# A change to a kernel

A Trainium2 kernel in raw Bass. Each change is traced through the code before it is run; then its result is given, and at the end why.

## The inputs

From the reference program:

~~~python
kernel_name = 'mk_gnn_ffn_d1_gnn_r32_7790d2'
~~~

The reference program's inputs, by name, type and shape:

~~~text
x: float32 [3125, 256]
src: int32 [50000]
dst: int32 [50000]
edge_attr_4: float32 [50000, 4]
edge_attr_8: float32 [50000, 8]
node_vec1: float32 [3125, 1]
L0_gnn_W_sc0: float32 [64, 64]
L0_gnn_W_sc1: float32 [64, 64]
L0_gnn_W_lin1_0: float32 [64, 64]
L0_gnn_W_lin1_1: float32 [64, 64]
L0_gnn_fc_w0: float32 [8, 64]
L0_gnn_fc_w1: float32 [64, 256]
L0_gnn_W_lin2_0: float32 [128, 64]
L0_gnn_W_lin2_1: float32 [128, 64]
L0_ffn_Wr: float32 [256, 8]
L0_ffn_W1s: float32 [256, 1024]
L0_ffn_b1s: float32 [1024]
L0_ffn_W2s: float32 [1024, 256]
L0_ffn_b2s: float32 [256]
L0_ffn_W1p: float32 [8, 256, 1024]
L0_ffn_b1p: float32 [8, 1024]
L0_ffn_W2p: float32 [8, 1024, 256]
L0_ffn_b2p: float32 [8, 256]
~~~

## The kernel

This version passes the check below. Parts that the changes do not touch are left out, as marked.

~~~python
from contextlib import ExitStack
import numpy as np
import concourse.bass as bass
from concourse import mybir
ALU = mybir.AluOpType
ACT = mybir.ActivationFunctionType
F32 = mybir.dt.float32
F32R = mybir.dt.float32r
I32 = mybir.dt.int32
AX_X = mybir.AxisListType.X
P = 128
NODES, FEAT, EDGES = 3125, 256, 50000
MUL, NB, RN, NUM_NEIGH = 64, 8, 64, 16.0
HID, EXPERTS = 1024, 8
# ... lines 15 to 19 left out
C = 4
STEP = C * P
T = -(-EDGES // STEP)
# ... lines 23 to 34 left out
KC = FEAT // P
FC = HID // P
SH = GROUP * P
SHH = SH // 2
WW = KC * HID + FC * FEAT
assert NG * GROUP == NT and T % 2 == 0 and T // 2 >= TILES + 1
C_S = float(np.float32(np.sin(np.pi / 8.0)))
C_X = float(np.float32(np.cos(np.pi / 8.0)))
INV_M = 1.0 / float(np.sqrt(MUL))
OUT_SCALE = C_X / float(np.sqrt(2 * MUL)) / float(np.sqrt(NUM_NEIGH)) / float(np.sqrt(RN))
# ... lines 45 to 47 left out
def gnn_moe_kernel(nc, x, src_t, dst_t, dst_w, sh_t, ele_t, z_t, w_sc0, w_sc1, w_l0, w_l1, fc0, fc1, w_20, w_21,
# ... lines 49 to 57 left out
    with ExitStack() as whole:
# ... lines 59 to 68 left out
        raw = keep("x_raw", [P, WW])
        whi0 = keep("x_whi0", [P, WW], F32R)
        wlo0 = keep("x_wlo0", [P, WW], F32R)
# ... lines 72 to 74 left out
        w_in, whi_done, wlo_done = (whole.enter_context(nc.semaphore(n)) for n in ("w_in", "whi_done", "wlo_done"))
        with ExitStack() as graph:
# ... lines 77 to 81 left out
            with ExitStack() as edges:
# ... lines 83 to 86 left out
                src_sb = ekeep("src_sb", [P, T, C], I32)
                dst_all = ekeep("dst_all", [P, T, C])
                w0 = ekeep("w0", [2 * NB, P])
                fc_w = ekeep("fc_w", [P, 4, MUL])
# ... lines 91 to 101 left out
def node_block(nc, v):
# ... lines 103 to 108 left out
    assert NG % 2 == 1
    with ExitStack() as ctx:
        def sb(name, shape, dt=F32):
            return ctx.enter_context(nc.sbuf_tensor(name, shape, dt))
# ... lines 113 to 120 left out
        wpair = sb("wpair", [P, 2, 4 * MUL])
# ... lines 122 to 137 left out
        dst_ti = sb("dst_ti", [P, T, C], I32)
# ... lines 139 to 155 left out
        def _(sp):
# ... lines 157 to 168 left out
            for n, column in enumerate((1, 0, 3, 2)):
                sp.dma_start(fc_w[:, n, :], v["fc1"][:, MUL * column:MUL * (column + 1)]).then_inc(fc_in, 16)
            sp.wait_ge(fczero, 1)
            sp.wait_ge(pool_step, 2)
            for half in range(2):
                sp.dma_start(w0[NB * half:NB * (half + 1), MUL * half:MUL * (half + 1)], v["fc0"][0:NB, 0:MUL]
# ... lines 175 to 204 left out
        def _(dve):
            link = chain_of(dve, dve_step)
            def normalize(g, tile):
# ... lines 208 to 220 left out
                for j in range(GROUP):
                    dve.wait_ge(turned, g * GROUP + j + 1)
                    row = x_sb[:, at(tile + j), :].rearrange("p o f -> p (o f)")
                    nc.vector.tensor_scalar(xn[:, j, 0:MUL], row[:, 0:MUL], mv[:, j, 0:1], rstd[:, j:j + 1],
                                            ALU.subtract, ALU.mult)
                    nc.vector.tensor_scalar(xn[:, j, MUL:].rearrange("p (c u) -> p u c", c=3),
                                            row[:, MUL:].rearrange("p (u c) -> p u c", c=3),
# ... lines 228 to 238 left out
            with dve.Fori(0, NG - 1) as h:
# ... lines 240 to 252 left out
        def _(act):
# ... lines 254 to 257 left out
            for pair in range(2):
                for half, (lin, own) in enumerate([(w_l0, w_sc0), (w_l1, w_sc1)] if pair == 0
                                                  else [(w_l1, w_sc1)] * 2):
                    rows = slice(MUL * half, MUL * half + MUL)
                    act.dma_start(wpair[rows, pair, MUL * half:MUL * half + MUL], lin).then_inc(w_in, 16)
                    act.dma_start(wpair[rows, pair, 2 * MUL + MUL * half:3 * MUL + MUL * half], own
                                  ).then_inc(w_in, 16)
            def square_root(g):
                act.wait_ge(aggr_done, g + 1)
                nc.scalar.activation(root[:], mv[:, :, 1], ACT.Sqrt, bias=eps[:]).then_inc(root_done, 1)
            def copy_columns(g, q, j):
                t, i = g * GROUP + j, (q + j) % 2
                act.wait_ge(turned, t + 1 + GROUP)
                act.wait_ge(mixed, t + 1)
                nc.scalar.activation(xT[:, i, :], psT[i][:, 0:FEAT], ACT.Copy).then_inc(xT_ready, 1)
            def copy_rows(g, q, j):
                t, i = g * GROUP + j, (q + j) % 2
                act.wait_ge(mixed, t + 1 + 2)
                pair = psH[i][:, :].rearrange("p (a k w) -> p a k w", a=2, k=2)
                nc.scalar.activation(x_sb[:, at(t), :].rearrange("p o (a w) -> p (o a) w", a=2), pair[:, :, 0, :],
                                     ACT.Copy, scale=zi[:, at(t)]).then_inc(h_ready, 1)
                nc.scalar.activation(s_sb[:, at(t), :].rearrange("p o (a w) -> p (o a) w", a=2), pair[:, :, 1, :],
                                     ACT.Copy, scale=zs[:, at(t)]).then_inc(s_ready, 1)
            def group(h, q, more):
                g = h * 2 + q
                for j in range(GROUP):
                    if j + 1 < GROUP:
                        copy_columns(g, q, j + 1)
                    elif more:
                        copy_columns(g + 1, 1 - q, 0)
                    copy_rows(g, q, j)
                    if j == 1 and more:
                        square_root(g + 1)
                first = act.snap(g * GROUP) if more else g * GROUP
                act.wait_ge(h_ready, (g + 1) * GROUP)
                act.dma_start(h_tab.rearrange("(t p) f -> p t f", p=P)[:, at(first, GROUP), :],
                              x_sb[:, at(first, GROUP), :]).then_inc(h_out, 16)
            square_root(0)
            act.wait_ge(zscaled, 1)
            act.sem_inc(xT_ready, 2)
            act.sem_inc(s_ready, 2)
            copy_columns(0, 0, 0)
            with act.Fori(0, NG // 2) as h:
                for q in range(2):
                    group(h, q, True)
            group(NG // 2, 0, False)
            act.wait_ge(h_out, 16 * NG)
        @block.tensor
        def _(pe):
            pe.sem_inc(turned, GROUP)
            pe.sem_inc(mixed, 2)
            pe.wait_ge(consts, 1)
            pe.wait_ge(pool_step, 5)
            pe.wait_ge(w_in, 16 * 8)
            def turn(g, q, j):
                t, i = g * GROUP + j, (q + j) % 2
                pe.wait_ge(xn_ready, t + 1)
                pe.wait_ge(xT_ready, t + 1)
                for a in range(2):
                    ins = nc.tensor.transpose(psT[i][:, P * a:P * a + P], xn[:, j, P * a:P * a + P], ident[:])
                ins.then_inc(turned, 1)
            def mix(g, q, j):
                t, i = g * GROUP + j, (q + j) % 2
                pe.wait_ge(xT_ready, t + 1 + 2)
                pe.wait_ge(s_ready, t + 1)
                for a in range(2):
                    ins = nc.tensor.matmul(psH[i][:, 4 * MUL * a:4 * MUL * (a + 1)],
                                           xT[:, i, P * a:P * a + P], wpair[:, a, :], start=True, stop=True)
                ins.then_inc(mixed, 1)
            def group(g, q, more):
                for j in range(GROUP):
                    if j + 1 < GROUP:
                        turn(g, q, j + 1)
                    elif more:
                        turn(g + 1, 1 - q, 0)
                    mix(g, q, j)
            turn(0, 0, 0)
            with pe.Fori(0, NG // 2) as h:
                for q in range(2):
                    group(h * 2 + q, q, True)
            group(NG - 1, 0, False)
def edge_block(nc, v):
    src_sb, dst_all, w0, fc_w = v["src_sb"], v["dst_all"], v["w0"], v["fc_w"]
    raw, w_in, iota_row = v["raw"], v["w_in"], v["iota_row"]
# ... lines 342 to 349 stand in the diff
        def pb(name):
            return ctx.enter_context(nc.psum_tensor(name, [P, 512], F32))
        def sem(name):
            return ctx.enter_context(nc.semaphore(name))
        key = sb("key", [P, T, C])
        window = sb("window", [P, T])
        row_t = sb("row_t", [1, T])
        low_row = sb("low_row", [1, T], I32)
# ... lines 358 to 364 stand in the diff
        blank = sb("blank", [P, ROW])
        warm = sb("e_warm", [P, 1])
        psE = [pb(f"psE{i}") for i in range(2)]
        psW = [ctx.enter_context(nc.psum_tensor(f"psW{i}", [P, C, 4, MUL], F32)) for i in range(2)]
        psY = [pb(f"psY{i}") for i in range(2)]
        z_out, all_blank = sem("z_out"), sem("all_blank")
        dve_step, pool_step, blank_set = sem("edve_step"), sem("epool_step"), sem("blank_set")
        e_in = [sem(f"ee_in{i}") for i in range(2)]
        sh_in = [sem(f"sh_in{i}") for i in range(2)]
        row_in = [sem(f"row_in{i}") for i in range(RING)]
        hid_done, silu_done = sem("hid_done"), sem("silu_done")
        w_done, prod_done, hot_done = sem("w_done"), sem("prod_done"), sem("hot_done")
        hots_done, seg_done, y_done = sem("hots_done"), sem("seg_done"), sem("y_done")
        gather_turn = sem("gather_turn")
        block = ctx.enter_context(nc.Block())
        @block.sync
        def _(sp):
            sp.wait_ge(blank_set, 1)
            sp.dma_start(out[NPAD:NPAD + P, :], blank[:, 0:FEAT]).then_inc(z_out, 16)
            R = sp.value_load(rounds_i[0:1, 0:1], min_val=1, max_val=NCOL // SPAN)
            with sp.Fori(0, R) as r:
                with sp.Fori(0, T // 2) as k:
                    for p in range(2):
                        t = k * 2 + p
                        first_edge = sp.snap(t * STEP)
                        sp.wait_ge(hid_done, r * T + t + 1)
                        for half in range(2):
                            sp.dma_start(e_st[p][NB * half:NB * (half + 1), :],
                                         ele_t[:, at(first_edge + PART * half, PART)]).then_inc(e_in[p], 16)
                        first_sh = sp.snap(t * (4 * C))
                        sp.wait_ge(hots_done, r * T + t + 1)
                        sp.dma_start(sh_st[p][:], sh_t[:, at(first_sh, 4 * C)]).then_inc(sh_in[p], 16)
                    first_slot = sp.snap(k * TOK)
                    sp.dma_start(slots_d[at(first_slot, TOK), :].rearrange("(n p) f -> p n f", p=P),
                                 blank[:].unsqueeze(1).to_broadcast([P, SUB, ROW])).then_inc(z_out, 16)
            load_weights(sp, raw, v["w1"], v["w2"], 0, w_in)
            sp.wait_ge(z_out, 16 + R * (16 * (T // 2)))
            sp.sem_inc(all_blank, 1)
            sp.wait_ge(w_in, 32)
        @block.gpsimd
        def _(pool):
            link = chain_of(pool, pool_step)
            link(pool.memset(blank[:], 0.0))
            link(pool.iota(blank[:, FEAT:FEAT + 1].bitcast(I32), [[0, 1]], base=NPAD, channel_multiplier=1))
# ... lines 409 to 416 stand in the diff
                    for c in range(C):
                        pool.indirect_dma_start(
                            out=rows[t % RING][:, c, :, :].rearrange("p a u -> p (a u)"), out_offset=None, in_=h_tab,
                            in_offset=bass.IndirectOffsetOnAxis(ap=src_sb[:, t, c:c + 1], axis=0),
                        ).then_inc(row_in[t % RING], 16)
        @block.scalar
        def _(act):
            R = act.value_load(rounds_i[0:1, 0:1], min_val=1, max_val=NCOL // SPAN)
            def silu(r, j, p):
                act.wait_ge(hid_done, r * T + j + 1 + 2)
                act.wait_ge(w_done, r * T + j + 1)
                nc.scalar.activation(hid[p][:], psE[p][:, 0:PART], ACT.Silu,
                                     scale=1.0 / float(np.sqrt(NB))).then_inc(silu_done, 1)
            def scale_hot(r, k, j, p):
                act.wait_ge(sh_in[p], 16 * (r * (T // 2) + k + 1))
                act.wait_ge(hot_done, r * T + j + 1)
                act.wait_ge(seg_done, r * T + j + 1)
                for c in range(C):
                    for n in range(4):
                        ins = nc.scalar.activation(hots[p][:, c, n, :], hot[p][:, c, :], ACT.Copy,
                                                   scale=sh_st[p][:, 4 * c + n:4 * c + n + 1])
                ins.then_inc(hots_done, 1)
            nc.scalar.activation(warm[:], iota_row[:, 0:1], ACT.Silu)
            act.sem_inc(silu_done, 2)
            act.sem_inc(hots_done, 2)
            with act.Fori(0, R) as r:
                silu(r, 0, 0)
                silu(r, 1, 1)
                scale_hot(r, 0, 0, 0)
                with act.Fori(0, T // 2 - 1) as k:
                    silu(r, k * 2 + 2, 0)
                    scale_hot(r, k, k * 2 + 1, 1)
                    silu(r, k * 2 + 3, 1)
                    scale_hot(r, k + 1, k * 2 + 2, 0)
                scale_hot(r, T // 2 - 1, T - 1, 1)
        @block.vector
        def _(dve):
            link = chain_of(dve, dve_step)
            link(nc.vector.tensor_copy(window[:], first_node[:]))
            setup_links = 1
            dve.sem_inc(prod_done, 2 * RING)
            dve.sem_inc(y_done, 2)
            R = dve.value_load(rounds_i[0:1, 0:1], min_val=1, max_val=NCOL // SPAN)
            def one_hot(r, j, p):
                dve.wait_ge(hots_done, r * T + j + 1)
                nc.vector.tensor_tensor(hot[p][:], iota_row[:, 0:SPAN].unsqueeze(1).to_broadcast([P, C, SPAN]),
                                        key[:, at(j), :].rearrange("p o c -> p (o c)").unsqueeze(2).to_broadcast([P, C, SPAN]),
                                        ALU.is_equal).then_inc(hot_done, 1)
# ... lines 465 to 471 stand in the diff
                nc.vector.tensor_tensor(out_p[:, :, 0, :], w[:, :, 0, :], x[:, :, 0, :], ALU.mult).then_inc(prod_done, 1)
                nc.vector.tensor_tensor(out_p[:, :, 4::2, :], w[:, :, 3:4, :].to_broadcast([P, C, 3, MUL]),
                                        x[:, :, 1:4, :], ALU.mult)
                nc.vector.tensor_tensor(out_p[:, :, 5::2, :], w[:, :, 1:2, :].to_broadcast([P, C, 2, MUL]),
                                        x[:, :, 0:1, :].to_broadcast([P, C, 2, MUL]), ALU.mult).then_inc(prod_done, 1)
            def add_y(r, j, p):
                low = dve.value_load(low_row[0:1, at(j)], min_val=0, max_val=NPAD)
                dve.wait_ge(seg_done, r * T + j + 1 + 2)
                dve.wait_ge(y_done, r * T + j + 2)
                acc = yT[:, :, at(low, SPAN)]
                nc.vector.tensor_tensor(acc, acc, psY[p][:, 0:REG * SPAN].rearrange("p (g n) -> p g n", g=REG), ALU.add
                                        ).then_inc(y_done, 1)
            with dve.Fori(0, R) as r:
                base = setup_links + r * 4
                n = [0]
                def step(ins):
                    n[0] += 1
                    ins.then_inc(dve_step, 1)
                    dve.wait_ge(dve_step, base + n[0])
                step(nc.vector.tensor_tensor(key[:], dst_all[:], window[:].unsqueeze(2).to_broadcast([P, T, C]),
                                             ALU.subtract))
                step(nc.vector.tensor_scalar(row_t[:], window[0:1, :], float(NPAD), None, ALU.min))
                step(nc.vector.tensor_copy(low_row[:], row_t[:]))
                step(nc.vector.tensor_scalar(window[:], window[:], float(SPAN), None, ALU.add))
                one_hot(r, 0, 0)
                one_hot(r, 1, 1)
                products(r, 0, 0, 0, 0)
# ... lines 499 to 514 stand in the diff
        def _(pe):
            R = pe.value_load(rounds_i[0:1, 0:1], min_val=1, max_val=NCOL // SPAN)
            pe.sem_inc(hid_done, 2)
            pe.sem_inc(w_done, 2)
            pe.sem_inc(seg_done, 2)
            def hidden(r, k, j, p):
                pe.wait_ge(e_in[p], 32 * (r * (T // 2) + k + 1))
                pe.wait_ge(silu_done, r * T + j + 1)
                nc.tensor.matmul(psE[p][:, 0:PART], w0[:], e_st[p][:], start=True, stop=True
                                 ).then_inc(hid_done, 1)
            def radial(r, j, p):
                pe.wait_ge(silu_done, r * T + j + 1 + 2)
                pe.wait_ge(prod_done, (r * T + j) * 2 + 2 * RING - 2)
                for c in (0, 2, 1, 3):
                    part = slice(MUL * (c // 2), MUL * (c // 2) + MUL)
                    ins = nc.tensor.matmul(psW[p][:, c, :, :],
                                           hid[p][part, P * (c % 2):P * (c % 2) + P],
                                           fc_w[part, :, :], start=True, stop=True)
                ins.then_inc(w_done, 1)
            def segment(r, j, p):
                pe.wait_ge(hots_done, r * T + j + 1 + 2)
                pe.wait_ge(y_done, r * T + j + 1)
                y = psY[p][:, 0:REG * SPAN].rearrange("p (g n) -> p g n", g=REG)
                pe.wait_ge(prod_done, (r * T + j) * 2 + 1 + 2 * RING)
                for c in range(C):
                    for g in range(2):
                        nc.tensor.matmul(y[:, g, :], prod[p][:, c, 2 * g:2 * g + 2, :].rearrange("p a u -> p (a u)"),
                                         hots[p][:, c, 0, :], start=(c == 0 and g == 0), stop=(c == C - 1),
                                         skip_group_check=True)
                pe.wait_ge(prod_done, (r * T + j) * 2 + 2 + 2 * RING)
                for c in range(C):
                    for n, first in enumerate((4, 5, 7)):
                        ins = nc.tensor.matmul(y[:, 2 + n, :],
                                               prod[p][:, c, first:first + 2, :].rearrange("p a u -> p (a u)"),
                                               hots[p][:, c, n + 1, :], start=False, stop=(c == C - 1),
                                               skip_group_check=True)
                ins.then_inc(seg_done, 1)
            with pe.Fori(0, R) as r:
                hidden(r, 0, 0, 0)
                hidden(r, 0, 1, 1)
                radial(r, 0, 0)
                with pe.Fori(0, T // 2 - 1) as k:
                    for p in range(2):
                        t = k * 2 + p
                        hidden(r, k + 1, t + 2, p)
                        radial(r, t + 1, 1 - p)
                        segment(r, t, p)
                radial(r, T - 1, 1)
                segment(r, T - 2, 0)
                segment(r, T - 1, 1)
def update_block(nc, v):
    s_sb, yT, zo, ident, logits = v["s_sb"], v["yT"], v["zo"], v["ident"], v["logits"]
    xnew_d, xn_d, xT_d = v["xnew_d"], v["xn_d"], v["xT_d"]
    raw, whi0, wlo0, whi_done, wlo_done = v["raw"], v["whi0"], v["wlo0"], v["whi_done"], v["wlo_done"]
    WP = WW // (NG - 1)
    assert NG % 2 == 1 and WP * (NG - 1) == WW
    with ExitStack() as ctx:
        def sb(name, shape, dt=F32):
            return ctx.enter_context(nc.sbuf_tensor(name, shape, dt))
        def pb(name):
            return ctx.enter_context(nc.psum_tensor(name, [P, 512], F32))
        def sem(name):
            return ctx.enter_context(nc.semaphore(name))
        w2 = sb("u_w2", [P, REG, 2, MUL])
        wr = sb("u_wr", [P, KC, EXPERTS])
        eps = sb("u_eps", [P, 1])
        warm = sb("u_warm", [P, 1])
        x_sb = sb("u_x", [P, NT, FEAT])
        gnn = sb("u_gnn", [P, GROUP, FEAT])
        stats = sb("u_stats", [P, GROUP, 6])
        mv = sb("u_mv", [P, GROUP, 2])
        root = sb("u_root", [P, GROUP])
        rstd = sb("u_rstd", [P, GROUP])
        xn = sb("u_xn", [P, GROUP, FEAT])
        xT = sb("u_xT", [P, 2, KC, P])
        scoresT = sb("u_scoresT", [EXPERTS, 2, P])
        xhi = [v["cols_hi"], sb("u_xhi1", [P, KC, SH], F32R)]
        xlo = [v["cols_lo"], sb("u_xlo1", [P, KC, SH], F32R)]
        psO = [pb(f"u_psO{i}") for i in range(2)]
        psX = [pb(f"u_psX{i}") for i in range(2)]
# ... lines 595 to 609 left out
        def _(sp):
            top, bottom = slice(0, MUL), slice(MUL, P)
            w_a, w_d = v["w_20"][0:MUL, :], v["w_20"][MUL:2 * MUL, :]
            w_b, w_c = v["w_21"][0:MUL, :], v["w_21"][MUL:2 * MUL, :]
# ... lines 614 to 643 left out
            with sp.Fori(0, NG // 2) as h:
# ... lines 645 to 654 left out
        def _(dve):
            nc.vector.memset(eps[:], EPS)
            dve.wait_ge(w_in, 16 * 11)
            nc.vector.tensor_scalar(w2[0:MUL, 2, 0, :], w2[0:MUL, 2, 0, :], INV_SQRT3, None, ALU.mult)
            nc.vector.tensor_scalar(w2[MUL:P, 3:REG, 0, :], w2[MUL:P, 3:REG, 0, :], INV_SQRT3, None, ALU.mult
# ... lines 660 to 669 left out
            def residual(g, j):
# ... lines 671 to 675 left out
                nc.vector.tensor_tensor(row[:, 0:MUL], row[:, 0:MUL], gnn[:, j, 0:MUL], ALU.add)
                cols = row[:, MUL:].rearrange("p (u c) -> p u c", c=3)
                nc.vector.tensor_tensor(cols, cols, gnn[:, j, MUL:].rearrange("p (c u) -> p u c", c=3),
# ... lines 679 to 685 left out
            def normalize(g, first_group):
# ... lines 687 to 701 left out
                if not first_group:
                    dve.wait_ge(whi_part, g)
                    part = at((g - 1) * WP, WP)
                    nc.vector.tensor_tensor(wlo0[:, part], raw[:, part], whi0[:, part].bitcast(F32), ALU.subtract
# ... lines 706 to 721 left out
            with dve.Fori(0, NG // 2) as h:
# ... lines 723 to 729 left out
        def _(act):
# ... lines 731 to 760 left out
            with act.Fori(0, NG // 2) as h:
# ... lines 762 to 779 left out
        def _(pe):
            pe.sem_inc(scored, 2)
            pe.sem_inc(scores_turned, 2)
            def mix(g, q, j):
                t, i = g * GROUP + j, (q + j) % 2
                pe.wait_ge(gnn_done, t + 1)
                o = psO[i][:, 0:FEAT].rearrange("p (c u) -> p c u", u=MUL)
# ... lines 787 to 840 left out
    top = sb("r_top", [P, NT])
# ... lines 842 to 855 left out
    need = sb("r_need", [P, E])
# ... lines 857 to 937 left out
def expert_blocks(nc, v):
    with ExitStack() as ctx:
        def sb(name, shape, dt=F32):
            return ctx.enter_context(nc.sbuf_tensor(name, shape, dt))
        whi = [v["whi0"], sb("x_whi1", [P, WW], F32R)]
        wlo = [v["wlo0"], sb("x_wlo1", [P, WW], F32R)]
# ... lines 944 to 963 left out
def shared_block(nc, v):
# ... lines 965 to 967 left out
    with ExitStack() as ctx:
        def sb(name, shape, dt=F32):
            return ctx.enter_context(nc.sbuf_tensor(name, shape, dt))
# ... lines 971 to 996 left out
        row_in = [sem(f"s_row_in{j}") for j in range(GROUP)]
# ... lines 998 to 1007 left out
        WP = WW // (NG - 1)
        UP = 2 * FC
        @block.sync
        def _(sp):
            def load_rows(turn, group):
                first = [sp.snap((group * GROUP + j) * P) if turn is not None else (group * GROUP + j) * P
                         for j in range(GROUP)]
                for j in range(GROUP):
                    if turn is not None:
                        sp.wait_ge(row_free, turn * GROUP + j + 1)
                    for k in range(2):
                        sp.dma_start(row[j][k][:, 0:FEAT], xn_d[at(first[j], P), :]).then_inc(row_in[j], 16)
# ... lines 1020 to 1042 left out
            with sp.Fori(1, NG - 1) as h:
# ... lines 1044 to 1061 left out
        def _(pool):
# ... lines 1063 to 1067 left out
            def send(g, group):
# ... lines 1069 to 1076 left out
                for j in range(GROUP):
                    pool.wait_ge(pos_staged, g * GROUP + j + 1)
                    pool.wait_ge(row_in[j], 32 * (g + 1))
# ... lines 1080 to 1088 left out
            with pool.Fori(0, NG - 1) as h:
                send(h + 1, h)
        @block.scalar
        def _(act):
# ... lines 1093 to 1113 left out
            with act.Fori(0, NG - 1) as h:
# ... lines 1115 to 1122 left out
        def _(dve):
# ... lines 1124 to 1181 left out
            with dve.Fori(0, NG - 1) as h:
# ... lines 1183 to 1196 left out
        def _(pe):
# ... lines 1198 to 1223 left out
            with pe.Fori(0, NG - 1) as h:
# ... lines 1225 to 1230 left out
def routed_block(nc, v):
    raw, whi, wlo, b1_sb, b2_sb = v["raw"], v["whi"], v["wlo"], v["b1_sb"], v["b2_sb"]
    w1, w2, out, slots_d, ident, counts_i = (v[k] for k in ("w1", "w2", "out", "slots_d", "ident", "counts_i"))
    with ExitStack() as ctx:
        def sb(name, shape, dt=F32):
            return ctx.enter_context(nc.sbuf_tensor(name, shape, dt))
# ... lines 1237 to 1240 left out
        rows = v["slot_tile"]
# ... lines 1242 to 1265 left out
        def experts(eng, expert):
# ... lines 1267 to 1270 left out
            with eng.Fori(0, EXPERTS // 2 - 1) as pair:
# ... lines 1272 to 1275 left out
        def further(eng, n, first, tile):
            with eng.Fori(2, n) as i:
# ... lines 1278 to 1288 left out
        def _(sp):
            def load_rows(s):
                first_row = sp.snap((s + 1) * TOK)
                sp.wait_ge(meta_done, s + 1)
                sp.dma_start(rows[:], slots_d[at(first_row, TOK), :].rearrange("(m p) f -> p m f", p=P)
# ... lines 1294 to 1353 left out
        def _(dve):
# ... lines 1355 to 1362 left out
            nc.vector.tensor_copy(meta[:], rows[:, :, FEAT:ROW].bitcast(I32)).then_inc(meta_done, 1)
# ... lines 1364 to 1370 left out
            def tile(s, after=None, pieces=0):
# ... lines 1372 to 1390 left out
                nc.vector.tensor_copy(meta[:], rows[:, :, FEAT:ROW].bitcast(I32)).then_inc(meta_done, 1)
# ... lines 1392 to 1406 left out
        def _(pe):
            pe.sem_inc(down_done, SUB)
            def turn(s):
                pe.wait_ge(rows_in, (s + 1) * 16)
                for k in range(KC):
                    for m in range(SUB):
                        ins = nc.tensor.transpose(psX[:, TOK * k + P * m:TOK * k + P * m + P],
                                                  rows[:, m, P * k:P * k + P], ident[:])
                ins.then_inc(turned, 1)
            turn(0)
# ... lines 1417 to 1422 left out
            def tile(s, h):
# ... lines 1424 to 1429 left out
                for f in range(FC):
# ... lines 1431 to 1433 left out
                    if f == FC // 2:
                        pe.wait_ge(xf_done, s + 1)
                        turn(s + 1)
# ... lines 1437 to 1442 left out
def kernel(**inputs):
# ... lines 1444 to 1446 left out
    def rows(m, n, mode="constant"):
        return np.pad(m, [(0, n - m.shape[0])] + [(0, 0)] * (m.ndim - 1), mode=mode)
    src = rows(a["src"], EPAD, "edge").reshape(T * C, P).T
    dst = rows(a["dst"], EPAD, "edge")
    sh = rows(a["edge_attr_4"], EPAD).reshape(T, C, P, 4).transpose(2, 0, 1, 3).reshape(P, T * C * 4)
    fc1 = a["L0_gnn_fc_w1"]
    columns = [fc1[:, MUL * k:MUL * (k + 1)] for k in (1, 0, 3, 2)]
    b1 = np.concatenate([a["L0_ffn_b1s"][None], a["L0_ffn_b1p"]]).reshape(EXPERTS + 1, FC, P).transpose(2, 0, 1)
    arrays = {
        "x": rows(a["x"], NPAD),
        "src_t": src,
        "dst_t": dst.reshape(T * C, P).T,
        "dst_w": dst.reshape(T, STEP),
        "sh_t": sh,
        "ele_t": rows(a["edge_attr_8"], EPAD).T,
        "z_t": rows(a["node_vec1"], NPAD).reshape(NT, P).T,
# ... lines 1463 to 1486 left out
~~~

## The check

Each version is built for the chip and then run in the instruction-level simulator with its race detector on. The run must end, and the outputs must be finite and agree with the reference within bounds. A version can fail by a data race, a semaphore race, a deadlock, NaN or inf, wrong values, a read of memory that it has not written, or a refusal by the build. The simulator fills memory that was never written with NaN and refuses most reads of bytes that still belong to an earlier tile.

## Change 1, to the kernel above

~~~diff
--- before.py
+++ after.py
@@ -342,8 +342,10 @@
     first_node, rounds_i, yT = v["first_node"], v["rounds_i"], v["yT"]
     h_tab, ele_t, sh_t, slots_d, out = v["h_tab"], v["ele_t"], v["sh_t"], v["slots_d"], v["out"]
     PART = STEP // 2
-    RING = 4
-    USES = [len(range(i, T, RING)) for i in range(RING)]
+    RING = 7
+    USES = T // RING
+    TURN = 2 * RING
+    assert T % TURN == 0
     with ExitStack() as ctx:
         def sb(name, shape, dt=F32):
             return ctx.enter_context(nc.sbuf_tensor(name, shape, dt))
@@ -358,7 +360,10 @@
         e_st = [sb(f"e_st{i}", [2 * NB, PART]) for i in range(2)]
         sh_st = [sb(f"sh_st{i}", [P, 4 * C]) for i in range(2)]
         hid = [sb(f"hid{i}", [P, PART]) for i in range(2)]
-        rows = [sb(f"rows{i}", [P, C, 4, MUL]) for i in range(RING)]
+        LENT = WW // (C * FEAT)
+        rows = [v["wlo0"][:, C * FEAT * i:C * FEAT * (i + 1)].bitcast(F32).rearrange("p (c a u) -> p c a u", c=C, a=4)
+                for i in range(LENT)]
+        rows += [sb(f"rows{i}", [P, C, 4, MUL])[:] for i in range(RING - LENT)]
         prod = [sb(f"prod{i}", [P, C, 9, MUL]) for i in range(2)]
         hot = [sb(f"hot{i}", [P, C, SPAN]) for i in range(2)]
         hots = [sb(f"hots{i}", [P, C, 4, SPAN]) for i in range(2)]
@@ -409,8 +414,6 @@
             pool.sem_inc(blank_set, 1)
             R = pool.value_load(rounds_i[0:1, 0:1], min_val=1, max_val=NCOL // SPAN)
             with pool.Fori(0, R) as r:
-                pool.wait_ge(prod_done, r * T * 2 + 2 * RING)
-                pool.sem_inc(gather_turn, 1)
                 for t in range(T):
                     pool.wait_ge(prod_done, (r * T + t) * 2 + 2)
                     pool.sem_inc(gather_turn, 1)
@@ -465,7 +468,7 @@
             def products(r, turn, j, p, ring):
                 dve.wait_ge(w_done, r * T + j + 1 + 2)
                 dve.wait_ge(seg_done, r * T + j + 1)
-                dve.wait_ge(row_in[ring], 16 * C * (r * USES[ring] + turn + 1))
+                dve.wait_ge(row_in[ring], 16 * C * (r * USES + turn + 1))
                 w, x, out_p = psW[p], rows[ring], prod[p]
                 nc.vector.tensor_tensor(out_p[:, :, 1:4, :], w[:, :, 2:3, :].to_broadcast([P, C, 3, MUL]),
                                         x[:, :, 1:4, :], ALU.mult)
@@ -499,16 +502,16 @@
                 one_hot(r, 2, 0)
                 products(r, 0, 1, 1, 1)
                 def turn_of(r, k, q, last=False):
-                    j = k * RING + 2 + q
+                    j = k * TURN + 2 + q
                     add_y(r, j - 2, q % 2)
                     if not last:
                         one_hot(r, j + 1, (q + 1) % 2)
-                    products(r, k + (2 + q) // RING, j, q % 2, (2 + q) % RING)
-                with dve.Fori(0, T // RING - 1) as k:
-                    for q in range(RING):
+                    products(r, k * 2 + (2 + q) // RING, j, q % 2, (2 + q) % RING)
+                with dve.Fori(0, T // TURN - 1) as k:
+                    for q in range(TURN):
                         turn_of(r, k, q)
-                for q in range(RING):
-                    turn_of(r, T // RING - 1, q, q == RING - 1)
+                for q in range(TURN - 2):
+                    turn_of(r, T // TURN - 1, q, q == TURN - 3)
                 add_y(r, T - 2, 0)
                 add_y(r, T - 1, 1)
         @block.tensor
~~~

### Trace

1. The diff, hunk by hunk.
 - Hunk 1: `RING` goes from 4 to 7, `USES` becomes the integer `T // RING`, `TURN = 2 * RING` is new, with an assert.
 - Hunk 2: `rows[0..LENT-1]` become views of `v["wlo0"]`, and the rest stay own SBUF tensors.
 - Hunk 3: the pool's wait on `prod_done` at the head of each round, and a `gather_turn` increment, are removed.
 - Hunk 4: the `row_in` threshold uses the scalar `USES`.
 - Hunk 5: the DVE loop is unrolled by 14 with new slot and turn indices and a tail of 12.
 - Unedited lines that follow `RING`: `row_in`, `dve.sem_inc(prod_done, 2 * RING)`, PE's `radial` and `segment` waits, `rows[t % RING]`.

2. Constants. `STEP` = 4·128 = 512 and `T` = ceil(50000/512) = 98. `TURN` = 14 and 98 = 7·14, so the assert holds. `USES` = 14, and every slot is used exactly 14 times a round. With the old ring, 98 % 4 was 2, so slots had 25, 25, 24 and 24 uses.

3. View shapes. `WW` = 2·1024 + 8·256 = 4096 and `C * FEAT` = 1024, so `LENT` = 4. Slots 0 to 3 cover columns 0-1023, 1024-2047, 2048-3071 and 3072-4095, with no overlap and no overrun. The split `(c a u)` with c=4, a=4 gives u=64, which matches `[P, C, 4, MUL]`. `RING - LENT` = 3 own tensors make seven. Own storage falls from four 4 KiB slots to three, so space shrinks. Both kinds are access patterns (`[:]` on the own ones), and `rows[...][:, c, :, :].rearrange(...)` and `x[:, :, 1:4, :]` index both alike.

4. Does `wlo0` hold live data during the edge block? It is kept under `whole`. The printed writer is the update block's `nc.vector.tensor_tensor(wlo0[:, part], raw[:, part], whi0[:, part].bitcast(F32), ALU.subtract`. With `WP * (NG - 1) == WW` its parts rewrite all 4096 columns. The edge block is printed in full and its weight load goes to `raw`, not `wlo0`. So the bytes are free there, as far as the printed lines go. The lines that build `v`, and most of the node block, are left out; no printed line shows another user. The key `"wlo0"` is read by two later blocks from their own `v`; whether the edge block receives the same dictionary is in left-out lines.

5. Can the update block's DVE write meet a late gather? Every gather's 64 counts are awaited by `products` on DVE, and the last tile, 97, is consumed there before `add_y(r, T - 1, 1)`. That last `add_y` needs `seg_done` for tile 97, hence both `prod_done` increments of 97. The later writer is the same engine, DVE, so reads and rewrite are ordered by semaphores through PE. That closes it without leaning on the block's end.

6. Element type. The gather writes float32 rows of `h_tab` into a `.bitcast(F32)` view, so no cast occurs and the values stay unrounded for the float32 products. Later the tensor is written by DVE under its own F32R type. Could the builder object to a float32 writer of an F32R tensor? The Trainium skill does not say; the expert matmuls that read it are in left-out lines. It remains a small unknown.

7. Slot reuse on pool: `pool.wait_ge(prod_done, (r * T + t) * 2 + 2)`. DVE starts the count at 14 and adds two per product.
 - t=0, r=0: needs 2, has 14 after the increment.
 - t=6: needs 14, met with no product done; slot 6 is fresh.
 - t=7: needs 16, which is product 0 complete; slot 0 is reused.
 - t=97: needs 196 = 14 + 2·91, so products 0 to 90 are complete; slot 97 % 7 = 6 was last used by tile 90.
 The threshold is even, so it corresponds to the second increment, on the last read of `x` in that product. DVE executes in order, so the earlier reads are over too.

8. The removed head wait. Was it needed between rounds? At r=1, t=0 the remaining wait needs 198 = 14 + 2·92, so products 0 to 91 are complete; tile 91 has slot 0. At r=1, t=6 it needs 210 = 14 + 2·98, all of round 0; slot 6 was tile 97. Because 98 is a multiple of 7 the slots run on across rounds, and the per-tile wait is enough. With four slots tile 96 had slot 0 while the sliding wait covered only tile 94; the drain was for that. `gather_turn` has no waiter in the printed block, so one fewer increment starves nothing. The gathers that now run early read `src_sb` and `h_tab`, neither written in this block.

9. Threshold of `products`: `16 * C * (r * USES + turn + 1)`, 64 per use.
 - Tile 0: slot 0, turn 0, 64.
 - k=0, q=4: j=6, slot 6, turn 0.
 - q=5: j=7, slot 0, turn 1, 128.
 - q=13: j=15, slot 1, turn 2.
 - k=3, q=9: j=53, slot 11 % 7 = 4, turn 6+1 = 7; 53 = 7·7+4.
 - Last: k=6, q=11: j=97, slot 6, turn 12+1 = 13, 14 uses, 896.
 Round 1, tile 0: 64·15, the fifteenth use. Could two uses of one slot be in flight and share counts? Gather t+7 waits for product t, which itself waited for its full 64, so each count is unambiguous. That agrees with the skill's DMA page on one semaphore per in-flight slot; the four DMAs sharing it are waited on by their full sum.

10. DVE loop cover. `Fori(0, 6)` with 14 bodies runs j=2..85; the tail k=6, q=0..11 runs 86..97. `one_hot` is called for 0, 1, 2 before the loop and j+1 inside: 3..86, then 87..97, skipped at q=11 = `TURN - 3`. `add_y` covers 0..95, then 96 and 97. Since 14k+2 is even, parity is q % 2. All tiles appear once.

11. PE waits. `radial` needs `2j + 2*RING - 2` = 2j+12 = 14 + 2(j-1), so products up to j-2 are done, those that used psW[j%2]. `segment` needs 2j+15 then 2j+16, the first and second increments of product j. These move with the seed, since both use `RING`. Deadlock: product j needs gather j, which needs only product j-7, so no cycle.

12. Resources. Three more semaphores are few against the 256 on the core, of which some are reserved. Pool may now have 28 gathers outstanding, of 128 rows each, about 9 descriptors per engine: roughly 252, against a carveout of 16 KiB per partition over 16 partitions for each ring, about 1024 per engine. `dve.value_load` in `add_y` is now expanded 14+12+2 = 28 times, where it was 4+4+2 = 10. Whether registers are released between them is not printed; this is a second small unknown.

13. Weighing. The riskiest new access is the gather into the `wlo0` views: closed for reuse by `pool.wait_ge(prod_done, (r * T + t) * 2 + 2)` and for its later owner by the chain of step 5. The removed drain is covered by 98 % 7 = 0. The remaining doubts are builder matters: the F32R tensor written as float32, and registers. The forecast is a pass.

Verdict before the run: it passes the check (chance of passing: 80 in 100).

### Result

The version passed the check. It also gave the right result on a Trainium2 chip.

## Why change 1 passed

A near version was refused by the build:

~~~text
AssertionError: ran out of SBUF while allocating tensor prod1 (dt.float32[128, 4, 9, 64]); need 9216B, have 8544B (base=220800, top=229344)
  line 1484, in kernel: gnn_moe_kernel(nc, **args)
  line 92, in gnn_moe_kernel: edge_block(nc, locals())
  line 364, in edge_block: prod = [sb(f"prod{i}", [P, C, 9, MUL]) for i in range(2)]
  line 351, in sb: return ctx.enter_context(nc.sbuf_tensor(name, shape, dt))
~~~

From that version to this one:

~~~diff
--- before.py
+++ after.py
@@ -361,5 +361,8 @@
         sh_st = [sb(f"sh_st{i}", [P, 4 * C]) for i in range(2)]
         hid = [sb(f"hid{i}", [P, PART]) for i in range(2)]
-        rows = [sb(f"rows{i}", [P, C, 4, MUL]) for i in range(RING)]
+        LENT = WW // (C * FEAT)
+        rows = [v["wlo0"][:, C * FEAT * i:C * FEAT * (i + 1)].bitcast(F32).rearrange("p (c a u) -> p c a u", c=C, a=4)
+                for i in range(LENT)]
+        rows += [sb(f"rows{i}", [P, C, 4, MUL])[:] for i in range(RING - LENT)]
         prod = [sb(f"prod{i}", [P, C, 9, MUL]) for i in range(2)]
         hot = [sb(f"hot{i}", [P, C, SPAN]) for i in range(2)]
~~~

The change needs seven gather slots where there were four, and SBUF has no room for seven new ones. The near version had `rows = [sb(f"rows{i}", [P, C, 4, MUL]) for i in range(RING)]`: 7 × 4096 B. Its message stops at `prod1`, "need 9216B, have 8544B". The differing lines lend four slots from `wlo0`, which is already kept under `whole`: `LENT` = 4096 / 1024 = 4, saving 16384 B. At `prod1` that gives 24928 B, leaving 15712 B after it; the build then fits the rest. This space rule comes from the message.

Lending is sound only if `wlo0` is idle during the edge block. The edge block's own lines use it only as `rows`, and the update block later rewrites every column, since `WP * (NG - 1) == WW`.

The other break point is the removed `prod_done` wait at the head of a round. `pool.wait_ge(prod_done, (r * T + t) * 2 + 2)` still covers it: with 14 seeded counts, the gather of a tile waits for the product seven tiles earlier. As 98 = 7 · 14, slots run on across rounds, so that product is the slot's last reader. With four slots, 98 % 4 = 2 broke that run, and the removed wait drained the round. These rules come from the code.

The trace in hindsight. Steps 7 and 8 decided reuse; steps 3 to 5 decided the loan. Recounted: threshold 198 = 14 + 2·92, 210 = 14 + 2·98, and 28 gathers at 9 descriptors make 252. Step 3 saw that own row storage shrinks to three slots, though not that the loan is what makes the ring fit.

Steps 4, 6 and 12 left points to left-out lines or the builder. The traceback's `edge_block(nc, locals())` shows how `v` is made, so `wlo0` reaches the block. The pass settles the float32 gather through the F32R tensor's view and the 28 expanded `value_load` calls for the build, and the correct result on the chip supports them there.

To carry over. When a ring of buffers is lengthened by lending it a tensor kept for a later phase, check the bytes saved, that tensor's other users in the lending phase, and whether the tile count is a multiple of the ring before accepting removal of a per-round drain.
